# A change to a kernel

A Trainium2 kernel in Tile. Each change is traced through the code before it is run; then its result is given, and at the end why.

## The inputs

From the reference program:

~~~python
kernel_name = 'mk_pixart_seq_d1_seqx_r4_8f379d'
~~~

The reference program's inputs, by name, type and shape:

~~~text
x: float32 [8, 512, 256]
cond_1024: float32 [8, 256]
ctx_1024: float32 [8, 64, 256]
L0_xcond_ln_gamma: float32 [256]
L0_xcond_ln_beta: float32 [256]
L0_xcond_Wq: float32 [256, 256]
L0_xcond_Wk: float32 [256, 256]
L0_xcond_Wv: float32 [256, 256]
L0_xcond_router_W: float32 [768, 3]
L0_xcond_router_b: float32 [3]
L0_xcond_e_w1: float32 [3, 768, 512]
L0_xcond_e_b1: float32 [3, 512]
L0_xcond_e_w2: float32 [3, 512, 256]
L0_xcond_e_b2: float32 [3, 256]
L0_xcond_gate_w1: float32 [768, 256]
L0_xcond_gate_b1: float32 [256]
L0_xcond_gate_w2: float32 [256, 256]
L0_xcond_gate_b2: float32 [256]
L0_xcond_out_w: float32 [256, 256]
L0_xcond_out_b: float32 [256]
~~~

## The kernel

This version passes the check below. Parts that the changes do not touch are left out, as marked.

~~~python
from contextlib import ExitStack
import concourse.bass as bass
import concourse.tile as tile
from concourse import mybir
from concourse.masks import make_identity
from concourse._compat import with_exitstack
F32 = mybir.dt.float32
AF = mybir.ActivationFunctionType
ALU = mybir.AluOpType
AX = mybir.AxisListType
PSUM = bass.MemoryType.PSUM
@with_exitstack
def kernel_body(
    ctx: ExitStack,
    tc: tile.TileContext,
    x: bass.AP,
    cond: bass.AP,
    context: bass.AP,
    ln_gamma: bass.AP,
    ln_beta: bass.AP,
    Wq: bass.AP,
    Wk: bass.AP,
# ... lines 23 to 36 left out
):
    nc = tc.nc
    P = 128
    B, T, H = x.shape
    CT = context.shape[1]
    E, C3, RH = e_w1.shape
    KH = H // P
    NT = T // P
    RC = RH // P
    NE = E * RC
    NCH = NE + H // P
    G0 = E * RH
    R0 = G0 + H
    ED = E - 1
    NP = B // 2
    LN_EPS = 1e-5
    SCALE = float(H) ** -0.5
    const = ctx.enter_context(tc.tile_pool(name="const", bufs=1))
    dram = ctx.enter_context(tc.tile_pool(name="dram", bufs=2, space=bass.MemoryType.DRAM))
    setup = ctx.enter_context(tc.tile_pool(name="setup", bufs=2))
    xpool = ctx.enter_context(tc.tile_pool(name="xpool", bufs=2))
    npool = ctx.enter_context(tc.tile_pool(name="npool", bufs=2))
    work = ctx.enter_context(tc.tile_pool(name="work", bufs=2))
    hpool = ctx.enter_context(tc.tile_pool(name="hpool", bufs=1))
    psum = ctx.enter_context(tc.tile_pool(name="psum", bufs=1, space=PSUM))
    spare = []
    bank_of = {}
    def bank(i, name):
        ps = psum.tile([P, 512], F32, tag=f"b{i}", name=name)
        bank_of[ps.name] = i
        return ps
    def spares(*banks):
        spare[:] = banks
    def misc(name):
        spare.append(spare.pop(0))
        return bank(spare[-1], name)
    spares(4, 6, 7)
    def h_tile(i, g, name):
        return hpool.tile([P, RC, T], F32, tag=f"h{i}{g}", name=name)
    ident = const.tile([P, P], F32, tag="ident", name="ident")
    make_identity(nc, ident)
    eps_t = const.tile([P, 1], F32, tag="eps_t", name="eps_t")
    warm_t = const.tile([P, 1], F32, tag="warm_t", name="warm_t")
    def load_table(func):
        nc.scalar.activation(warm_t, warm_t, func)
    x_sb = {}
    TB = 32
    NH = T // 2
    NJ = NH // TB
    SIDES = [(i, h) for i in range(2) for h in range(2)]
    def side(i, h):
        q = (2 * i + h) * TB
        return slice(q, q + TB)
    def tile_rows(rows, a, h):
        lo = h * NH + a * P
        return rows[lo : lo + P, :].rearrange("(j r) d -> r j d", r=TB)
    def load_x(b):
        x_sb[b] = xpool.tile([P, NT, H], F32, tag="x", name=f"x_{b}")
        j, a = b // 2, b % 2
        if j == 0:
            rows = x[b].rearrange("(t p) d -> p t d", p=P)
            for ts in [slice(t, t + 1) for t in range(NT)] if a == 0 else [slice(0, NT)]:
                nc.sync.dma_start(x_sb[b][:, ts, :], rows[:, ts, :])
            return
        for i, h in SIDES:
            nc.sync.dma_start(x_sb[b][side(i, h), :, :], tile_rows(x[2 * j + i], a, h))
    def load_x_blocks(b):
        S["xb", b] = xpool.tile([P, KH, T], F32, tag="xb", name=f"xb_{b}")
        load_blocks(S["xb", b], x[b])
    def rows_of(w):
        return w.rearrange("(k p) n -> p k n", p=P)
    def pairs_of(w):
        return w.rearrange("(p k) n -> p k n", p=P)
    NX = B * CT // P
    HK = KH * RH
    def scratch(i, g, name):
        return h_tile(i, g, name).rearrange("p r t -> p (r t)")
    def by_k(flat, n):
        return flat.rearrange("p (k n) -> p k n", n=n)
# ... lines 116 to 126 left out
    NL = 2 * P + H
# ... lines 128 to 137 left out
    NR = NE + 5 * KH + E * KH
    anchor = slice(2 * H, 3 * H)
    rb_c = const.tile([ED, 2], F32, tag="rb_c", name="rb_c")
# ... lines 141 to 156 left out
    def load_router():
        rb_rows = router_b.rearrange("(e o) -> e o", o=1)
        nc.gpsimd.dma_start(rw, rows_of(router_W))
        nc.gpsimd.dma_start(rb_c[:, 0:1], rb_rows[1:, :])
        nc.gpsimd.dma_start(rb_c[:, 1:], rb_rows[0:1, :].to_broadcast([ED, 1]))
    rwd = const.tile([P, 3 * KH, ED], F32, tag="rwd", name="rwd")
    w1 = const.tile([P, 2 * KH, R0 + ED], F32, tag="w1", name="w1")
    ws = const.tile([P, 3, R0 // (2 * P), P], F32, tag="ws", name="ws")
    S1, S2, S4 = range(3)
    def load_first(g):
        src, n = (e_w1[g], RH) if g < E else (gate_w1, H)
        cs = slice(g * RH, g * RH + n)
        nc.sync.dma_start(w1[:, KH:, cs], rows_of(src[H : 2 * H, :]))
        nc.sync.dma_start(w1[:, :KH, cs], rows_of(src[:H, :]))
    def load_anchor(g):
        src = e_w1[g] if g < E else gate_w1
        nc.sync.dma_start(wa[g], rows_of(src[anchor, :]))
    def combine(a, sums, add):
        (a11, a12), (a21, a22) = a
        s1, s2, s4 = sums
        add(s1, a21, a22, ALU.add)
        add(s2, s1, a11, ALU.subtract)
        add(a21, a11, a21, ALU.subtract)
        add(s4, a12, s2, ALU.subtract)
    def combine_gate():
        combine(
            [[gw2_sb[:, k, i * P : (i + 1) * P] for k in range(2)] for i in range(2)],
            [gw2s[:, s, :] for s in (S1, S2, S4)],
            nc.gpsimd.tensor_tensor,
        )
    def combine_weights(g):
        n = RH if g < E else H
        qs = slice(g * RH // (2 * P), (g * RH + n) // (2 * P))
        a = w1[:, :KH, g * RH : g * RH + n].rearrange("p k (q i c) -> p k q i c", i=2, c=P)
        combine(
            [[a[:, k, :, i, :] for k in range(2)] for i in range(2)],
            [ws[:, s, qs, :] for s in (S1, S2, S4)],
            nc.gpsimd.tensor_tensor,
        )
    cols = const.tile([P, NR], F32, tag="cols", name="cols")
# ... lines 197 to 202 left out
    QB = 32
    condT = const.tile([P, KH, QB], F32, tag="condT", name="condT")
    nc.gpsimd.memset(condT, 0.0)
    vT = const.tile([P, KH, B * CT], F32, tag="vT", name="vT")
    mr = const.tile([P, KH, B, CT], F32, tag="mr", name="mr")
    nc.gpsimd.memset(rw2, 0.0)
    def router_weights():
        nc.gpsimd.tensor_tensor(
            rwd, rw[:, :, 1:], rw[:, :, 0:1].to_broadcast([P, 3 * KH, ED]), ALU.subtract
        )
        nc.gpsimd.tensor_copy(w1[:, KH:, R0:], rwd[:, KH : 2 * KH, :])
        for m in range(KH):
            nc.gpsimd.tensor_copy(mr[:, m, :, 0], rwd[:, m, 0:1].to_broadcast([P, B]))
        nc.gpsimd.tensor_copy(rw2[:, :, 1], rwd[:, :KH, 1])
        nc.gpsimd.tensor_tensor(rb_c[:, 0:1], rb_c[:, 0:1], rb_c[:, 1:], ALU.subtract)
    gg = const.tile([P, H], F32, tag="gg", name="gg")
    turn = [0]
    def either(name):
        turn[0] += 1
        return bank((1, 2, 0, 3)[turn[0] % 4], name)
    ps_wake = []
    def wake(n):
        if not ps_wake:
            ps_wake.append(misc("ps_wake"))
        zeros = nc.const_aps.tensor(0.0, [P, P], F32)
        for _ in range(n):
            nc.tensor.matmul(ps_wake[0][:, :P], zeros, zeros, start=True, stop=True)
    def small_transposes():
        pt = either("pt_rows")
        nc.tensor.transpose(pt[:, :P], rows, ident)
        nc.vector.tensor_copy(cols, pt[:, :NR])
        nc.gpsimd.tensor_copy(b2T[:, :, :E], b2_c.rearrange("p e k -> p k e"))
        nc.vector.tensor_copy(
            condT[:, :, :B], pt[:, NR : NR + KH * B].rearrange("p (b k) -> p k b", k=KH)
        )
    def context_transposes(d):
        pt = either(f"pt_ctx_{d}").rearrange("p (k b t q) -> p k b t q", k=KH, b=B, t=NX // 2)
        for k in range(KH):
            for t in range(NX // 2):
                nc.tensor.transpose(
                    pt[:, k, :, t, :], ctx_sb[:, d * (NX // 2) + t, k : H : KH], ident
                )
        dst = ctxT.rearrange("p k (b h c) -> p (k b) h c", b=B, h=2)[:, :, d, :]
        src = pt.rearrange("p k b t q -> p (k b) (t q)")
        (nc.scalar.copy if d else nc.vector.tensor_copy)(dst, src)
    def transpose_weights(dst, w_sb, name, evacuate, in_order=False):
        pt = either(f"pt_{name}")
# ... lines 250 to 260 left out
    def project(w_sb, src, evacuate, name, ms=range(KH), parts=1):
        def part(t, h):
            return t.rearrange("p (b h c) -> p b h c", b=B, h=parts)[:, :, h, :]
        for m in ms:
            ps = either(f"ps_{name}_{m}")
            for h in range(parts):
                for k in range(KH):
                    nc.tensor.matmul(
                        part(ps, h), w_sb[:, k, m * P : (m + 1) * P], part(src[:, k, :], h),
                        start=(k == 0 and h == 0), stop=(k == KH - 1), skip_group_check=h > 0,
                    )
            evacuate(m, ps)
    def keep_v(m, ps):
        nc.scalar.copy(vT[:, m, :], ps)
    def join_keys():
        ps = either("ps_kq").rearrange("p (m n) -> p m n", n=H)
        for m in range(KH):
            for k in range(KH):
                nc.tensor.matmul(
                    ps[:, m, :], wkT[:, k, m * P : (m + 1) * P], wqT[:, k, :],
                    start=(k == 0), stop=(k == KH - 1),
                )
        nc.scalar.copy(wkqT, ps)
    def keep_m(m, ps):
        ps = ps.rearrange("p (b c) -> p b c", c=CT)
        first = m0[:, m * B : (m + 1) * B]
        nc.scalar.copy(first, ps[:, :, 0])
        nc.vector.tensor_tensor(
            mr[:, m, :, 1:], ps[:, :, 1:], first.unsqueeze(2).to_broadcast([P, B, CT - 1]), ALU.subtract
        )
    rbias = const.tile([P, NP, ED], F32, tag="rbias", name="rbias")
    def row_half(i):
        return slice(i * CT, (i + 1) * CT)
    rbd = dram.tile([2, NP, ED], F32, tag="rbd", name="rbd")
# ... lines 295 to 308 left out
    def store_router_anchor():
        nc.gpsimd.dma_start(rbd.rearrange("i j e -> e (i j)"), rrow)
    def load_router_column():
        nc.gpsimd.dma_start(
            rw_all.rearrange("p d e -> p (d e)"),
            router_W[:H, :].rearrange("d e -> (d e)").partition_broadcast(P),
        )
        nc.gpsimd.dma_start(gamma_all, ln_gamma.partition_broadcast(P))
    def router_column():
        nc.gpsimd.tensor_tensor(gg, rw_all[:, :, ED], rw_all[:, :, 0], ALU.subtract)
        nc.gpsimd.tensor_tensor(gg, gg, gamma_all, ALU.mult)
    def spread_router_bias():
        for i in range(2):
            nc.gpsimd.dma_start(
                rbias[row_half(i), :, :].rearrange("p j e -> p (j e)"),
                rbd[i].rearrange("j e -> (j e)").partition_broadcast(CT),
            )
    def store_router_rows(j):
        S["vrd", j] = dram.tile([2, ED, CT], F32, tag="vrd", name=f"vrd_{j}")
        for i in range(2):
            nc.gpsimd.dma_start(
                S["vrd", j][i].rearrange("e c -> c e"), S["vw", j][row_half(i), R0:]
            )
    def spread_router_rows(j):
        vrd = S.pop(("vrd", j))
        S["vr", j] = work.tile([P, ED, 2, TB], F32, tag="vr", name=f"vr_{j}", bufs=1)
        for i in range(2):
            nc.gpsimd.dma_start(
                S["vr", j][row_half(i), :, :, :].rearrange("p e g c -> p (e g c)"),
                vrd[i].rearrange("e c -> (e c)").partition_broadcast(CT),
            )
    abias = const.tile([P, NCH, B], F32, tag="abias", name="abias")
    ar = {}
    def anchor_rows(g):
        n = RC if g < E else KH
        ps = (either if g == E else misc)(f"ps_ar_{g}")[:, : n * QB]
        for k in range(KH):
            w = wa[g][:, k, :].rearrange("p (c i f) -> p i c f", i=P // QB, f=QB)
            for i in range(P // QB):
                nc.tensor.matmul(
                    ps[i * QB : (i + 1) * QB, :].rearrange("p (c f) -> p c f", f=QB),
                    condT[:, k, :], w[:, i, :, :], start=(k == 0), stop=(k == KH - 1),
                )
        ar[g] = setup.tile([P, n * QB], F32, tag="ar", name=f"ar_{g}")
        nc.vector.transpose(ar[g], ps)
    def anchor_columns(g):
        n = RC if g < E else KH
        cs = slice(g * RC, g * RC + n)
        nc.vector.tensor_tensor(
            abias[:, cs, :],
            ar[g].rearrange("p (c b) -> p c b", b=QB)[:, :, :B],
            b1_c[:, cs].unsqueeze(2).to_broadcast([P, n, B]),
            ALU.add,
        )
    w2o = const.tile([P, NE, H], F32, tag="w2o", name="w2o")
    w2s = const.tile([P, 3, NE // 2, P], F32, tag="w2s", name="w2s")
    b2o = const.tile([P, KH, E], F32, tag="b2o", name="b2o")
    b2T = const.tile([P, KH, QB], F32, tag="b2T", name="b2T")
    nc.gpsimd.memset(b2T, 0.0)
    ow_sb = const.tile([P, KH, H], F32, tag="ow_sb", name="ow_sb")
    gw2_sb = const.tile([P, KH, H], F32, tag="gw2_sb", name="gw2_sb")
    gw2s = const.tile([P, 3, P], F32, tag="gw2s", name="gw2s")
    w2 = {}
    def load_blocks(dst, src):
        for k in range(dst.shape[1]):
            for i in range(P // TB):
                lo = k * P + i * TB
                nc.sync.dma_start(
                    dst[i * TB : (i + 1) * TB, k, :].rearrange("r (j c) -> r j c", c=TB),
                    src[:, lo : lo + TB].rearrange("(j r) c -> r j c", r=TB),
                )
    def late_scratch():
        scr = scratch(1, 1, "scr_wa")
        wa[1], wa[2] = by_k(scr[:, :HK], RH), by_k(scr[:, HK:], RH)
        scr = scratch(0, 2, "scr_w2")
        w2[0], w2[1] = by_k(scr[:, :HK], RH), by_k(scr[:, HK:], RH)
        scr = scratch(1, 2, "scr_w2T")
        w2[2], w2["T"] = by_k(scr[:, :HK], RH), by_k(scr[:, HK:], RH)
    def load_second(e):
        load_blocks(w2[e], e_w2[e])
    def transpose_second(e):
        for k in range(KH):
            nc.vector.transpose(w2["T"][:, k, :], w2[e][:, k, :])
    def second_layer(e):
        w2T = w2["T"]
        for i in range(0, RC, 2):
            ps = misc(f"ps_w2o_{e}_{i}")
            for d in range(2):
                for k in range(KH):
                    nc.tensor.matmul(
                        ps[:, d * H : (d + 1) * H], w2T[:, k, (i + d) * P : (i + d + 1) * P], ow_sb[:, k, :],
                        start=(k == 0), stop=(k == KH - 1),
                    )
            c = e * RC + i
            nc.scalar.copy(w2o[:, c : c + 2, :].rearrange("p c n -> p (c n)"), ps)
    def combine_second(e):
        a = w2o[:, e * RC : (e + 1) * RC, :].rearrange("p (q k) (i c) -> p q k i c", k=2, i=2)
        combine(
            [[a[:, :, k, i, :] for k in range(2)] for i in range(2)],
            [w2s[:, s, e * RC // 2 : (e + 1) * RC // 2, :] for s in (S1, S2, S4)],
            nc.gpsimd.tensor_tensor,
        )
    def second_bias():
# ... lines 412 to 419 left out
        blocks = setup.tile([P, KH * QB], F32, tag="ar", name="b2b")
# ... lines 421 to 427 left out
    S = {}
    unsummed = []
    def aggregate(most=0):
        while len(unsummed) > most:
            nc.vector.bn_aggr(*unsummed.pop(0))
    def statistics(b, t0, t1):
        j, i = b // 2, b % 2
        if b % 2 == 0 and t0 == 0:
            S["mv", j] = work.tile([P, 2, NT, nc.vector.BN_AGGR_DIM], F32, tag="mv", name=f"mv_{j}")
        for t in range(t0, t1):
            st = work.tile([P, nc.vector.BN_STATS_DIM], F32, tag="st", name=f"st_{b}_{t}")
            nc.vector.bn_stats(st, x_sb[b][:, t, :])
            unsummed.append((S["mv", j][:, i, t, :], st))
            aggregate(1)
    def deviation(b):
        aggregate()
        j, i = b // 2, b % 2
        S["sd", b] = work.tile([P, NT], F32, tag="sd", name=f"sd_{b}")
        nc.scalar.activation(S["sd", b], S["mv", j][:, i, :, 1], AF.Sqrt, bias=eps_t)
    def normalize(b, t0=0, t1=NT):
        mv = S["mv", b // 2][:, b % 2]
        if t0 == 0:
            S["rstd", b] = work.tile([P, NT], F32, tag="rstd", name=f"rstd_{b}")
            nc.vector.reciprocal(S["rstd", b], S["sd", b])
        rstd = S["rstd", b]
        xn = x_sb[b]
        for t in range(t0, t1):
            nc.vector.tensor_scalar(
                xn[:, t, :], x_sb[b][:, t, :], mv[:, t, 0:1], rstd[:, t : t + 1], ALU.subtract, ALU.mult
            )
        S["xn", b] = xn
    def scale_x(dst, k, src, vector):
        if vector:
            nc.vector.tensor_scalar(
                dst, src, gamma_c[:, k : k + 1], beta_c[:, k : k + 1], ALU.mult, ALU.add
            )
        else:
            nc.scalar.activation(
                dst, src, AF.Identity, bias=beta_c[:, k : k + 1], scale=gamma_c[:, k : k + 1]
            )
    def transpose_x(b, banks):
        S["nxT", b] = npool.tile([P, KH, T], F32, tag="nxT", name=f"nxT_{b}")
        for k in range(KH):
            pt = banks[k](f"pt_x_{b}_{k}")
            for t in range(NT):
                nc.tensor.transpose(
                    pt[:, t * P : (t + 1) * P], S["xn", b][:, t, k * P : (k + 1) * P], ident
                )
            scale_x(S["nxT", b][:, k, :], k, pt, b > k)
    def logits(j):
        if ("lg", j) not in S:
            S["lg", j] = work.tile([P, E, NJ], F32, tag="lg", name=f"lg_{j}")
            nc.gpsimd.memset(S["lg", j][:, 0, :], 0.0)
        return S["lg", j]
    def router_part(b, t0=0, t1=NT):
        j, a = b // 2, b % 2
        lg = logits(j)
        junk = work.tile([P, H], F32, tag="pv", name=f"junk_{b}", bufs=1)
        sums = lg[:, 2, a * NT : (a + 1) * NT]
        if j == 0:
            sums = work.tile([P, NT], F32, tag="ls", name=f"ls_{b}")
# ... lines 489 to 498 left out
    def store_x(b):
        j, a = b // 2, b % 2
        if a == 0:
            S["xd", j] = dram.tile([2, T, H], F32, tag="xd", name=f"xd_{j}")
        for i, h in SIDES:
            nc.sync.dma_start(tile_rows(S["xd", j][i], a, h), S["xn", b][side(i, h), :, :])
    def regroup_x(b):
        xg = work.tile([P, KH, T], F32, tag="xg", name=f"xg_{b}", bufs=1)
        load_blocks(xg, S["xd", b // 2][b % 2])
        S["xg", b] = xg
    def transpose_blocks(b):
        xg = S.pop(("xg", b))
        nxT = npool.tile([P, KH, T], F32, tag="nxT", name=f"nxT_{b}")
        S["nxT", b] = nxT
        for k in range(KH):
            nc.vector.transpose(nxT[:, k, :], xg[:, k, :])
            scale_x(nxT[:, k, :], k, nxT[:, k, :], False)
    def combine_x(j, engine, ts=range(4)):
        b11, b21, b12, b22 = (S["nxT", 2 * j + i][:, k, :] for i in range(2) for k in range(KH))
        if 0 in ts:
            S["T", j] = work.tile([P, 3, T], F32, tag="T", name=f"T_{j}", bufs=1)
        t1, t2, t4 = (S["T", j][:, i, :] for i in range(3))
        t3 = b12
        for i, (dst, p, q) in enumerate(((t1, b12, b11), (t2, b22, t1), (t3, b22, b12), (t4, b21, t2))):
            if i in ts:
                engine.tensor_tensor(dst, p, q, ALU.subtract)
    def scores(j):
# ... lines 526 to 536 left out
        w = work.tile([P, 2, NJ, TB], F32, tag="w", name=f"w_{j}", bufs=1)
# ... lines 538 to 542 left out
        mx = work.tile([P, NJ], F32, tag="mx", name=f"mx_{j}")
        nc.vector.tensor_reduce(mx, tokens, AX.XY, ALU.max)
        sm = work.tile([P, NJ], F32, tag="sm", name=f"sm_{j}")
# ... lines 546 to 550 left out
        nmx = work.tile([P, NJ], F32, tag="nmx", name=f"nmx_{j}")
# ... lines 552 to 557 left out
    def sum_weights(j):
        nc.vector.tensor_reduce(
            S["sm", j], S["w", j].rearrange("p g j c -> p j g c"), AX.XY, ALU.add
        )
    def by_token(a):
        return a.unsqueeze(1).unsqueeze(3).to_broadcast([P, 2, NJ, TB])
    def softmax(j):
        w, sm = S["w", j], S.pop(("sm", j))
        rs = work.tile([P, NJ], F32, tag="rs", name=f"rs_{j}")
        nc.vector.reciprocal(rs, sm)
        nc.vector.tensor_tensor(w, w, by_token(rs), ALU.mult)
    def turn_weights(j):
        wT, w = work.tile([P, T], F32, tag="wT", name=f"wT_{j}", bufs=1), S["w", j]
        S["wT", j] = wT
        nc.vector.transpose(wT, w.rearrange("p g j c -> p (g j c)"))
        for i, h in SIDES:
            nc.vector.transpose(
                wT[side(i, 1 - h), h * NH : (h + 1) * NH],
                w[side(i, h), 1 - h, :, :].rearrange("p j c -> p (j c)"),
            )
    def router_logits(j):
        w, lg, vr = S["w", j], S["lg", j], S["vr", j]
        le = work.tile([P, ED, NJ], F32, tag="le", name=f"le_{j}")
        for e in range(ED):
            pv = work.tile([P, 2, NJ, TB], F32, tag="pv", name=f"pv_{j}_{e}", bufs=1)
# ... lines 583 to 592 left out
        mx = work.tile([P, NJ], F32, tag="rmx", name=f"rmx_{j}")
# ... lines 594 to 597 left out
    def router_exp(j):
        S["ex", j] = work.tile([P, E, NJ], F32, tag="ex", name=f"ex_{j}")
        nc.scalar.activation(S["ex", j], S.pop(("lg", j)), AF.Exp)
    pr = const.tile([P, TB], F32, tag="pr", name="pr")
    nc.gpsimd.memset(pr, 0.0)
    def router(j):
        ex = S.pop(("ex", j))
        sm = work.tile([P, NJ], F32, tag="rsm", name=f"rsm_{j}")
        nc.vector.tensor_reduce(sm, ex.rearrange("p e j -> p j e"), AX.X, ALU.add)
        rs = work.tile([P, NJ], F32, tag="rrs", name=f"rrs_{j}")
        nc.vector.reciprocal(rs, sm)
        nc.vector.tensor_tensor(
            pr[:, : E * NJ].rearrange("p (e j) -> p e j", j=NJ),
            ex, rs.unsqueeze(1).to_broadcast([P, E, NJ]), ALU.mult,
        )
    def spread_probabilities(j):
        n = E * NJ
        prT = work.tile([P, TB], F32, tag="prT", name=f"prT_{j}", bufs=1)
        nc.vector.transpose(prT, pr)
        pd = dram.tile([len(SIDES), E * NH], F32, tag="pd", name=f"pd_{j}")
# ... lines 618 to 621 left out
        S["pb", j] = work.tile([P, 2, 2, E, NH], F32, tag="pb", name=f"pb_{j}", bufs=1)
# ... lines 623 to 625 left out
    def by_side(flat):
        return flat.rearrange("p (h t) -> p h t", h=2)
    def value_weights(j, g, copy=nc.scalar.copy, whole=True):
        if ("vw", j) not in S:
            S["vw", j] = work.tile([P, R0 + ED], F32, tag="vw", name=f"vw_{j}", bufs=1)
# ... lines 631 to 633 left out
        for k in range(KH):
# ... lines 635 to 640 left out
            )
        copy(vw, ps)
        if whole and g < E:
            value_differences(j, g)
    def values(j, c=0):
        return S["vw", j] if j < 2 or c >= NE else w1[:, KH + j - 2, :]
    def value_differences(j, g):
        odd = values(j)[CT:, g * RH : (g + 1) * RH]
        odd = odd.rearrange("p (q i c) -> p q i c", i=2, c=P)
        nc.vector.tensor_tensor(odd[:, :, 0, :], odd[:, :, 0, :], odd[:, :, 1, :], ALU.subtract)
    V = {}
    def values_together(e, point):
        def add(dst, a, b):
            nc.gpsimd.tensor_tensor(dst, a, b, ALU.add)
        def sub(dst, a, b):
            nc.gpsimd.tensor_tensor(dst, a, b, ALU.subtract)
        def load(name, k, g):
            nc.sync.dma_start(V[name], e_w1[g][H + k * P : H + (k + 1) * P, :])
        def added(name, k, g):
            nc.gpsimd.dma_start(V[name], e_w1[g][H + k * P : H + (k + 1) * P, :], accum_op=ALU.add)
        def summed(dst, src):
            nc.gpsimd.dma_start(dst, src, accum_op=ALU.add)
        def v(j, k):
            return vT[:, k, j * P : (j + 1) * P]
        def w(k, g):
            return w1[:, KH + k, g * RH : (g + 1) * RH]
        def out(g):
            return S["vw", 1][:, g * RH : (g + 1) * RH]
        def home(tag, *names):
            t = work.tile([P, T], F32, tag=tag, name=f"v_{names[0]}", bufs=2 if tag == "yb" else 1)
            n = len(names)
            for m, name in enumerate(names):
                V[name] = t[:, m * (T // n) : (m + 1) * (T // n)]
            return t
        def pair_of(pool, shape, tag, *names):
            t = pool.tile(shape, F32, tag=tag, name=f"v_{names[0]}").rearrange("p a b -> p (a b)")
            V[names[0]], V[names[1]] = t[:, :T], t[:, T:]
        def multiply(c, lhsT, rhs, n=None):
            if n is not None:
                V[c] = bank(n, f"ps_v{c}")
            product(V[c], lhsT, rhs, start=n is not None)
        def single(c, lhsT, rhs, dst):
            ps = misc(f"ps_v{c}")
            product(ps, lhsT, rhs, start=True)
            nc.scalar.copy(dst, ps)
        def read(c, dst, sign=1):
            if sign > 0:
                nc.scalar.copy(dst, V[c])
            else:
                nc.scalar.mul(dst, V[c], -1.0)
        def vector(dst, c, op):
            nc.vector.tensor_tensor(dst, dst, V[c], op)
        at = e, point
        if at == (0, "A"):
            home("yb", "F1")
            home("r21", "G1")
            load("F1", 1, 0)
            load("G1", 0, 0)
        elif at == (0, "B"):
            added("F1", 1, 1)
        elif at == (1, "S"):
            home("r11", "F3")
            pairs = home("w", "a9", "a1", "a11", "a7").rearrange("p (n c) -> p n c", c=P)
            home("yb", "na4", "na2", "a5", "a3")
            pair_of(xpool, [P, KH, T], "xb", "t5", "t21")
            pair_of(xpool, [P, KH, T], "xb", "t6", "t22")
            home("r12", "t1")
            home("r22", "t31")
            nc.scalar.copy(V["F3"], V["F1"])
            added("F3", 0, 0)
            added("G1", 1, 0)
            every = vT[:, :, P:].rearrange("p k (n c) -> p k n c", c=P)
            add(V["a5"], v(1, 1), v(2, 1))
            sub(pairs[:, :3, :], every[:, 0, :, :], every[:, 1, :, :])
            sub(V["na4"], v(2, 1), v(3, 1))
            sub(V["na2"], V["na4"], v(2, 0))
            sub(V["a3"], V["a1"], V["a11"])
            add(V["a11"], V["a9"], V["a11"])
            add(V["a7"], v(1, 1), v(2, 0))
        elif at == (1, "A"):
            spares(7)
            single("c6", V["a5"], w(1, 2), V["t6"])
        elif at == (1, "B"):
            spares(7, 4, 6)
            multiply("c1", v(3, 1), w(1, 1), 5)
            read("c1", w(1, 1))
        elif at == (1, "C"):
            pair_of(xpool, [P, NT, H], "x", "F5", "Fb")
            pair_of(xpool, [P, NT, H], "x", "G3", "G2")
            load("G2", 1, 0)
            load("G3", 0, 0)
            multiply("c1", V["na2"], V["F3"])
            read("c1", V["t21"], -1)
            single("c5", V["na4"], V["G1"], V["t5"])
            added("F3", 0, 1)
            added("G2", 1, 2)
            added("G3", 0, 2)
        elif at == (1, "D"):
            multiply("c1", V["a1"], V["F1"])
            read("c1", V["t1"], -1)
            t = home("pv", "na8", "na6", "nv2", "na10").rearrange("p (n c) -> p n c", c=P)
            ahead = vT[:, 0, 2 * P :].rearrange("p (n c) -> p n c", c=P)
            nc.scalar.mul(t[:, 2:, :], ahead, -1.0)
            sub(t[:, :2, :], t[:, 2:, :], v(1, 0).unsqueeze(1).to_broadcast([P, 2, P]))
            sub(V["na10"], V["na10"], V["a9"])
        elif at == (1, "D late"):
            multiply("c1", V["a3"], w(0, 0))
            read("c1", w(1, 0), -1)
        elif at == (1, "E"):
            nc.scalar.copy(V["Fb"], V["G2"])
            added("Fb", 0, 0)
            summed(V["t1"], V["t5"])
            summed(V["t21"], V["t5"])
            added("G3", 0, 1)
        elif at == (2, "A"):
            nc.scalar.copy(V["F5"], V["F3"])
            added("F5", 0, 2)
            added("Fb", 0, 2)
        elif at == (2, "C"):
            nc.sync.dma_start(w(0, 0), V["t1"])
            multiply("c3", V["nv2"], V["F3"], 6)
            read("c3", V["t31"])
            summed(V["t21"], V["t31"])
        elif at == (2, "D"):
            multiply("c3", V["a7"], V["F5"])
            read("c3", V["t22"])
            added("F5", 1, 2)
            summed(V["t22"], V["t6"])
        elif at == (2, "E"):
            S["vw", 1] = work.tile([P, R0 + ED], F32, tag="vw", name="vw_1", bufs=1)
            V["G5"] = work.tile([P, 3, T], F32, tag="T", name="v_G5", bufs=1)[:, 0, :]
            multiply("c3", V["na8"], w(0, 2))
            read("c3", out(0))
            read("c3", out(2), -1)
        elif at == (E, "begin"):
            spares(4)
            nc.scalar.copy(V["G5"], V["Fb"])
            added("G5", 0, 1)
            multiply("c4", v(3, 0), w(0, 1), 7)
            vector(w(1, 1), "c4", ALU.add)
            nc.scalar.mul(w(0, 1), V["t21"], -1.0)
        elif at == (E, "P1"):
            multiply("c2", v(1, 1), V["F5"], 6)
            vector(out(2), "c2", ALU.add)
            read("c2", w(0, 2), -1)
            summed(w(0, 2), V["t22"])
        elif at == (E, "P5"):
            multiply("c2", V["na6"], V["Fb"])
            read("c2", out(1))
            multiply("c4", V["na10"], V["G5"])
            vector(out(0), "c2", ALU.subtract)
            vector(out(1), "c4", ALU.subtract)
        elif at == (E, "P6"):
            spares(4, 6)
            multiply("c4", V["a9"], V["G3"])
            vector(out(0), "c4", ALU.add)
        elif at == (E, "P2"):
            multiply("c4", V["a11"], V["G2"])
            nc.vector.tensor_tensor(w(1, 2), w(1, 0), V["c4"], ALU.add)
            nc.scalar.mul(w(1, 2), w(1, 2), -1.0)
    GROUPS = (NE // 2, *range(NE // 2))
    PAIRS = [(1 + 2 * e, 2 + 2 * e) for e in range(E)]
    Z_BANKS = ((5, 7), (0, 2), (5, 7))
    U, Z, Y = {}, {}, {}
    last_half, finished = {}, {}
    def product(ps, lhsT, rhs, start=False):
        return nc.tensor.matmul(ps, lhsT, rhs, start=start, stop=True, skip_group_check=not start)
    def half_product(ps, lhsT, rhs, half, start=False):
        prior_half, prior = last_half.get(ps.name, (half, None))
        if prior_half == half or start:
            ins = product(ps, lhsT, rhs, start)
        else:
            tag = bank_of[ps.name]
            if tag not in finished:
                finished[tag] = [tc.alloc_semaphore(f"half_{tag}"), 0]
            finished[tag][1] += 1
            prior.then_inc(finished[tag][0])
            group = f"half_{tag}_{finished[tag][1]}"
            tc.add_to_no_dep_group(group, prior.ins)
            tc.no_tile_sem_insts.add(prior.ins.name)
            nc.tensor.wait_ge(*finished[tag])
            ins = product(ps, lhsT, rhs, start)
            tc.declare_fence(ins.ins, group=group)
        last_half[ps.name] = half, ins
    def read_bank(ps):
        last_half.pop(ps.name, None)
    def fresh(j, e):
        for n, y, z in zip(PAIRS[e], (4, 6), Z_BANKS[e]):
            Y[n], Z[n] = bank(y, f"ps_y_{j}_{n}"), bank(z, f"ps_z_{j}_{n}")
    def evidence(j, groups, W=None):
        todo = []
        for n, new in groups:
            c = 2 * GROUPS[n]
            for i, ps in ((0, Y[n] if new else U[n]), (1, Z[n])):
                todo.append((ps, i, c + (i if new else 1 - i), new))
        if W is not None:
            c = 2 * GROUPS[0]
            todo[:0] = [(Y[0], 0, c, False), (Z[0], 1, c, False)]
            todo[4:4] = [(U[0], 0, c + 1, False), (W, 1, c + 1, True)]
        for ps, i, c, start in todo:
            half = slice(i * CT, (i + 1) * CT)
            product(ps, values(j, c)[half, c * P : (c + 1) * P], S["wT", j][half, :], start=start)
    def chunk(n, i, d):
        if n == 0:
            return S["hg", i, d]
        c = 2 * GROUPS[n] + d
        return S["h", i, c // RC][:, c % RC, :]
    def silu(j, n, i, d, src=None):
        c = 2 * GROUPS[n] + d
        h = chunk(n, i, d)
        nc.scalar.activation(
            h, h if src is None else src, AF.Silu, bias=abias[:, c, 2 * j + i : 2 * j + i + 1]
        )
    def add(n, i, d, part):
        h = chunk(n, i, d)
        nc.vector.tensor_tensor(h, h, part, ALU.add)
    def keep_part(n, i, d, part):
        nc.scalar.copy(chunk(n, i, d), part)
    def hidden(j, q, k, i):
        return S["h", i, 2 * q // RC][:, (2 * q + k) % RC, :]
# ... lines 861 to 864 left out
        def a(k, d):
            return w1[:, k, (c + d) * P : (c + d + 1) * P]
# ... lines 867 to 876 left out
    def nx_product(j, n, which, start=False):
        product(*nx_operands(j, n, which), start=start)
    late = []
    def weigh_early(n):
        late.append((n, 0, 0))
    def weigh_rest(n):
        late.extend(((n, 1, 1), (n, 0, 1), (n, 1, 0), (n, None, None)))
    def weigh(j, most):
        for m, i, d in late[:most]:
            weigh_chunk(j, m, i, d)
        del late[:most]
    def weigh_chunk(j, m, i, d):
        q = GROUPS[m]
        if d is None:
            b12 = hidden(j, q, 0, 1)
            nc.vector.tensor_tensor(b12, b12, hidden(j, q, 0, 0), ALU.subtract)
        else:
            h = by_side(hidden(j, q, d, i))
            nc.vector.tensor_tensor(h, h, S["pb", j][:, i, :, 2 * q // RC, :], ALU.mult)
    def gate_layer(j, steps):
        n = 0
        for i in range(2):
            for k in range(KH):
                S["hg", i, k] = hpool.tile([P, T], F32, tag=f"hg{i}{k}", name=f"hg_{2 * j + i}_{k}")
        U[n], Z[n], Y[n] = (bank(i, f"ps_{u}_{j}_{n}") for i, u in ((0, "u"), (2, "z"), (3, "y")))
        nx_product(j, n, 1, True)
        keep_part(n, 0, 0, U[n])
        if j == 0:
            anchor_columns(E)
            anchor_columns(0)
        spares(7, 5)
        nx_product(j, n, 5, True)
        keep_part(n, 1, 1, Z[n])
        for step in steps.get("gate first", ()):
            step()
        nx_product(j, n, 2, True)
        nx_product(j, n, 6)
        keep_part(n, 1, 0, U[n])
        for step in steps.get("gate early", ()):
            step()
        nx_product(j, n, 3)
        for step in steps.get("gate", ()):
            step()
        nx_product(j, n, 7)
        add(n, 1, 1, U[n])
        for step in steps.get("gate end", ()):
            step()
        if j:
            return
        W = bank(1, f"ps_w_{j}")
        fresh(j, 0)
        evidence(j, [(m, True) for m in PAIRS[0]], W=W)
        add(n, 0, 0, Y[n])
        add(n, 1, 0, Z[n])
        add(n, 1, 1, W)
        silu(j, n, 0, 0)
    def finish_groups(j, groups):
        for n in groups:
            silu(j, n, 0, 1, U[n])
            if n:
                add(n, 1, 0, Z[n])
    def finish_odd(j, groups):
        for n in groups:
            silu(j, n, 1, 0)
    def expert_layer(j, e, steps):
        a, b = PAIRS[e]
        def run(point):
            for step in steps.get((e, point), ()):
                step()
        if e:
# ... lines 947 to 1007 left out
    SLOTS = (
        "Y.0 W.0 | vw",
        "P2.2 P5.2 | r a00.0",
        "P1.1 Z.1 | w11.0 s00.0 s11.0",
        "P4.0 Z.2 | st0.0",
        "U.0 P1.1 | st0.1 st0.2",
        "P5.2 Z.0 | k00.1 st0.3",
        "P1.2 P4.0 | k11.2 a10.0",
        "P2.3 P5.1 | st1.0 s10.0 st1.1 s01.0",
        "Y.2 P1.2 | st1.2",
        "P2.1 V.2 | st1.3 k00.2 g0 dev",
        "P6.1 P2.2 | g1",
        "P1.3 P3.2 | a00.2",
        "P6.2 P6.1 | g2 g3",
        "P3.2 P1.3 | k10.1 nm0.0",
        "Y.1 P5.3 | nm0.1 k00.3 nm0.2",
        "P5.1 Z.3 | nm0.3 xd0 s00.2 nm1.0 nm1.1",
        "Y.3 P6.2 | k11.1 nm1.2 nm1.3 xd1 xb0 xg xb1",
        "P7.1 P2.1 | w00.2 k10.2 lg0.0",
        "P5.3 P2.3 | a10.2",
        "P6.3 P7.1 | a00.1 s10.2 a00.3 k11.3",
        "P7.2 V.1 | a11.1 s00.1",
        "P1.4 P6.3 | w10.2 s00.3 w00.1",
        "Y.4 P7.2 | s11.1 w00.3 k10.3",
        "P1.6 P1.4 | a11.2",
        "U.1 P3.3 | w11.1 s11.2 lg0.1 k00.4",
        "P4.1 V.3 | w11.2",
        "U.2 P1.6 | lg0.2 lg0.3",
        "P4.2 P4.1 | lg1.0 k00.6 lg1.1",
        "P6.4 P3.1 | s01.1 lg1.2 lg1.3",
        "P7.3 P4.2 | w01.1",
        "P3.1 P6.4 | df.2 s01.2",
        "P6.6 P7.3 | w01.2 k10.4 a10.1",
        "P3.3 P5.6 | a11.3 s10.1",
        "P1.5 P6.6 | a10.3 s11.3 w10.1",
        "P7.4 Z.6 | s10.3 w11.3 k10.6",
        "P2.4 P1.5 | w10.3",
        "P4.3 P5.5 | df.1 k00.5 df.3",
        "U.3 P2.4 |",
        "P5.6 Z.5 | a00.4",
        "P6.5 P4.3 | s00.4 k11.6 w00.4",
        "P7.6 Z.4 | s01.3",
        "P5.5 P6.5 | w01.3",
        "P2.5 P7.6 | k10.5 k11.5",
        "Y.5 P3.6 | a11.6",
        "Y.6 P7.4 | s11.6 w11.6",
        "P7.5 P5.4 |",
        "P4.6 V.5 |",
        "P5.4 P7.5 |",
        "U.6 P3.5 | k11.4 a11.5",
        "P2.6 V.6 | a11.4 s11.5 s11.4 w11.5",
        "P3.5 P2.5 | w11.4",
        "P4.5 V.4 | a10.5",
        "U.5 P2.6 | a00.5 s10.5 s00.5",
        "U.4 P3.4 | w10.5 a00.6",
        "P4.4 P4.5 | w00.5 s00.6",
# ... lines 1064 to 1066 left out
    LATE = (
# ... lines 1068 to 1071 left out
    HOME = {
# ... lines 1073 to 1076 left out
    def half_layers(j):
        W = {}
        banks_of = {"U": U, "V": Z, "Y": Y, "Z": Z, "W": W}
        def target(kind, n):
            role = kind[0] if kind[0] != "P" else nx_role(kind)
            dst = banks_of[role]
            key = f"{'Z' if role == 'V' else role}.{n}"
            fresh_ = (n or role == "W") and (j, key) not in opened
            if fresh_:
                opened.add((j, key))
                dst[n] = bank(HOME[key], f"ps_{key[0].lower()}_{j}_{n}")
            return dst, fresh_
        def nx_role(kind):
            return {"2": "Y", "3": "Z", "5": "Z"}.get(kind[1], "U")
        def half(token, k):
            kind, n = token.split(".")
            n = int(n)
# ... lines 1094 to 1118 left out
        def step(token):
# ... lines 1120 to 1137 left out
            if kind[0] == "k":
                part = Z[n] if d and i else U[n]
                keep_part(n, i, d, part)
                read_bank(part)
            elif kind == "w11" and not n:
                add(n, 1, 1, W[0])
                read_bank(W[0])
            elif kind[0] == "w":
                weigh_chunk(j, n, i, d)
            elif kind[0] == "a":
                part = {(0, 0): Y, (1, 1): U, (1, 0): Z}[i, d][n]
                add(n, i, d, part)
                read_bank(part)
            elif kind == "s01":
                silu(j, n, 0, 1, U[n])
                read_bank(U[n])
# ... lines 1154 to 1159 left out
        for slot in SLOTS:
            products, steps = slot.split("|")
            for k, token in enumerate(products.split()):
                half(token, k)
            for token in steps.split():
                step(token)
        S["late", j] = [lambda t=tokens: [step(x) for x in t.split()] for tokens in LATE]
    gate_sums = {}
    def gate_differences(j, steps=range(4)):
        (b11, b12), (b21, b22) = [[S["hg", i, k] for i in range(2)] for k in range(2)]
        if 0 in steps:
            gate_sums[j] = [
                work.tile([P, T], F32, tag=tag, name=f"g_{name}_{j}", bufs=n)
                for name, tag, n in (("t2", "r21", 1), ("t3", "yb", 2), ("t4", "yb", 2))
            ]
        t2, t3, t4 = gate_sums[j]
        todo = ((b12, b12, b11), (t2, b22, b12), (t3, t2, b11), (t4, b21, t2))
        for n in steps:
            dst, p, m = todo[n]
            nc.vector.tensor_tensor(dst, p, m, ALU.subtract)
    def outputs(j, steps):
        last = j == NP - 1
        def run(point):
            for step in steps.get(point, ()):
                step()
        hg = [[S["hg", i, k] for i in range(2)] for k in range(2)]
        (b11, b12), (b21, b22) = hg
        gw = [[gw2_sb[:, k, i * P : (i + 1) * P] for k in range(2)] for i in range(2)]
        def scratch_x(tag):
            return work.tile([P, T], F32, tag=tag, name=f"g_{tag}_{j}", bufs=1)
        def gate(k, i, src, part=None):
            if part is not None:
                nc.vector.tensor_tensor(hg[k][i], src, part, ALU.add)
                src = hg[k][i]
            nc.scalar.activation(hg[k][i], src, AF.Sigmoid, bias=gb2_c[:, k : k + 1])
# ... lines 1195 to 1202 left out
        finish()
        nc.scalar.copy(g1, u)
        nc.scalar.copy(g22, z)
        spares(6, 7, 4)
        product(y, gw[0][1], b21, start=True)
        product(u, gw2s[:, S2, :], t2)
        nc.scalar.copy(g2, u)
        finish_silu()
        gate(0, 0, g1, y)
# ... lines 1212 to 1214 left out
        gate(1, 1, g22, u)
        run("begin")
        weigh_last()
        run("gate")
        NQ = NE // 2
        pb = S["pb", j]
        def a(q, i, k):
            return w2o[:, 2 * q + k, i * P : (i + 1) * P]
        def experts(ps, lhs, k, i, start=False, point=None):
            for q in range(NQ):
                if point is not None and q == NQ // 2:
                    run(point)
                product(ps, lhs(q), hidden(j, q, k, i), start=start and q == 0)
        def combo(s):
            return lambda q: w2s[:, s, q, :]
        def subtract(dst, other):
            (k, i), (k2, i2), (k3, i3) = dst, *other
            for e in range(E):
                d, p, m = (
                    S["h", ii, e].rearrange("p (q k) t -> p q k t", k=2)[:, :, kk, :]
                    for kk, ii in ((k, i), (k2, i2), (k3, i3))
                )
                nc.vector.tensor_tensor(d, p, m, ALU.subtract)
        def bias_sum(role, i, row):
            r = work.tile([P, T], F32, tag=role, name=f"{role}_{j}", bufs=1)
            nc.scalar.activation(
                by_side(r), pb[:, row, :, 1, :], AF.Identity, bias=b2o[:, i, 0:1],
                scale=b2o[:, i, 1:2],
            )
            for e in range(2, E):
                nc.vector.scalar_tensor_tensor(
                    by_side(r), pb[:, row, :, e, :], b2o[:, i, e : e + 1], by_side(r), ALU.mult, ALU.add
                )
            return r
        def keep(r, ps):
            nc.vector.tensor_tensor(r, r, ps, ALU.add)
        def store(yb, i, row, ts, queues):
            rows_out = out[2 * j + row, ts, :].rearrange("(j r) c -> r j c", r=TB)
            for m in range(P // TB):
                lo = i * P + m * TB
                queues[m % len(queues)].dma_start(
                    rows_out[:, :, lo : lo + TB],
                    yb[m * TB : (m + 1) * TB, ts].rearrange("r (j c) -> r j c", c=TB),
                )
        def finish(r, ps, i, row):
            yb = work.tile([P, T], F32, tag="yb", name=f"yb_{2 * j + row}_{i}")
            nc.vector.tensor_tensor(r, r, ps, ALU.add)
            nc.vector.tensor_tensor(r, r, S["hg", row, i], ALU.mult)
            nc.vector.transpose(yb, r)
            nc.gpsimd.tensor_tensor(yb, yb, S["xb", 2 * j + row][:, i, :], ALU.add)
            store(yb, i, row, slice(0, T), (nc.sync,))
        def finish_early(r, i, row):
            xb = S["xb", 2 * j + row][:, i, :]
            yb = work.tile([P, T], F32, tag="yb", name=f"yb_{2 * j + row}_{i}")
            nc.vector.transpose(yb, xb)
            nc.vector.tensor_tensor(r, r, S["hg", row, i], ALU.mult)
            nc.vector.tensor_tensor(r, r, yb, ALU.add)
        def gated(ps, i, row, ts):
            g = S["hg", row, i][:, ts]
            nc.vector.tensor_tensor(g, ps, g, ALU.mult)
            return g
        def finish_late(r, ps, i, row):
            g = gated(ps, i, row, slice(0, T))
            nc.vector.tensor_tensor(r, r, g, ALU.add)
            nc.vector.transpose(g, r)
            store(g, i, row, slice(0, T), (nc.sync,))
# ... lines 1281 to 1288 left out
        keep(r11, u)
        run("P1")
        experts(z, combo(S1), 0, 1, start=True)
        subtract((0, 1), ((1, 1), (0, 1)))
        keep(r22, z)
        subtract((0, 0), ((0, 1), (0, 0)))
        run("P5")
        experts(u, combo(S2), 0, 1)
        keep(r12, u)
        run("P6")
        if j + 1 < NP:
            experts(y, lambda q: a(q, 0, 1), 1, 0, start=True, point="P2 half")
            finish(r11, y, 0, 0)
            run("P2")
            subtract((0, 1), ((1, 0), (0, 1)))
            experts(u, lambda q: a(q, 1, 0), 0, 0)
# ... lines 1305 to 1313 left out
        def turn_rest(r):
            rest = work.tile([P, 2, NT, P], F32, tag="xg", name="rest", bufs=1)
            for n, part in enumerate((S["hg", 0, 0], r)):
                pt = misc(f"pt_rest_{n}")
                for t in range(NT):
                    ts = slice(t * P, (t + 1) * P)
                    nc.tensor.transpose(pt[:, ts], part[:, ts], ident)
                nc.scalar.copy(rest[:, n, :, :].rearrange("p t c -> p (t c)"), pt)
            return rest
        def token_experts(ps, t):
            for q in range(NQ):
                product(ps, hidden(j, q, 1, 0)[:, t * P : (t + 1) * P], a(q, 0, 1), start=q == 0)
        def finish_rows(y, rest, ps, t, queue):
            nc.vector.tensor_tensor(y, ps, rest[:, 0, t, :], ALU.mult)
            nc.vector.tensor_tensor(y, y, rest[:, 1, t, :], ALU.add)
            queue.dma_start(out[2 * j, t * P : (t + 1) * P, :P], y)
# ... lines 1330 to 1342 left out
        y = work.tile([P, NT, P], F32, tag="yb", name="y_rows")
        for t in range(NT):
            finish_rows(y[:, t, :], rest, tokens[t], t, nc.sync if t % 2 else nc.scalar)
    with tc.manual_schedule(engines=None):
# ... lines 1347 to 1351 left out
        for d in range(2):
            half = slice(d * NX // 2, (d + 1) * NX // 2)
            nc.sync.dma_start(ctx_sb[:, half, :], ctx_rows[:, half, :])
        nc.sync.dma_start(wv_sb, pairs_of(Wv))
        load_table(AF.Sqrt)
# ... lines 1357 to 1364 left out
        transpose_weights(wkT, wk_sb, "wk", nc.vector.tensor_copy)
        transpose_weights(wqT, wq_sb, "wq", nc.scalar.copy, True)
        wake(1)
        context_transposes(0)
# ... lines 1369 to 1408 left out
        for j in range(NP):
            within, between = {}, {}
            def put(where, n, step, *args):
                where.setdefault(n, []).append(lambda: step(*args))
            if j == 0:
                for e, points in enumerate(("AB", "SABCDE", "ACDE")):
                    for point in points:
                        put(within, (e, point), values_together, e, point)
                put(within, "gate first", value_weights, 0, 0, nc.scalar.copy, False)
                put(within, "gate early", value_differences, 0, 0)
                put(within, "gate early", value_weights, 0, 1, nc.scalar.copy, False)
                put(within, "gate", load_table, AF.Silu)
                put(within, (0, "S"), combine_x, 0, nc.vector, (3,))
# ... lines 1422 to 1445 left out
                put(within, (1, "B"), combine_second, 1)
                put(within, (1, "C"), transpose_second, 2)
                put(within, (1, "C"), anchor_columns, 2)
                put(within, (1, "D"), second_layer, 2)
                put(within, (1, "D"), combine_second, 2)
                put(within, (1, "D"), values_together, 1, "D late")
            if j == 0:
                put(within, (2, "A"), gate_differences, 0)
            if j + 1 < NP:
                b0, b1 = 2 * j + 2, 2 * j + 3
                if j + 2 < NP:
                    put(between, "begin" if j else "P7", load_x, b0 + 2)
                    put(between, "begin" if j else "P7", load_x, b1 + 2)
                if j == 0:
                    put(between, "P6", load_x_blocks, 0)
                    put(between, "P6", load_x_blocks, 1)
                if j == 0:
                    for b in (b0, b1):
                        put(within, (0, "D"), statistics, b, 0, NT)
                    for b in (b0, b1):
                        put(within, (1, "S"), deviation, b)
                    for b in (b0, b1):
                        put(within, (1, "S"), normalize, b)
                        put(within, (1, "S"), store_x, b)
                    put(within, (1, "C"), regroup_x, b0)
                    put(within, (1, "B"), router_part, b0)
                    put(within, (1, "B"), router_part, b1)
                put(between, "begin", transpose_blocks, b0)
                put(between, "gate", regroup_x, b1)
                put(between, "begin", value_weights, j + 1, E)
                put(between, "begin", store_router_rows, j + 1)
                put(between, "begin", spread_router_rows, j + 1)
                put(between, "P5", transpose_blocks, b1)
                put(between, "P2 half", scores, j + 1)
                put(between, "P2 half", combine_x, j + 1, nc.gpsimd)
                put(between, "P7", softmax, j + 1)
                put(between, "P7", turn_weights, j + 1)
                put(between, "P7", router_logits, j + 1)
                if j:
                    put(between, "P5", value_differences, j + 1, 0)
                    put(between, "P3", value_differences, j + 1, 2)
                else:
                    put(between, "P7", value_differences, 1, 0)
                    put(between, "P3", value_differences, 1, 2)
                put(between, "P3", router_exp, j + 1)
            if j == 0:
                for point in ("begin", "P1", "P5", "P6", "P2"):
                    put(between, point, values_together, E, point)
            gate_layer(j, within)
            if j:
                half_layers(j)
            else:
                for e in range(E):
                    expert_layer(j, e, within)
            outputs(j, between)
_INS = ["x", "cond_1024", "ctx_1024"] + [
    "L0_xcond_" + n
    for n in (
        "ln_gamma", "ln_beta", "Wq", "Wk", "Wv", "router_W", "router_b", "e_w1", "e_b1", "e_w2",
        "e_b2", "gate_w1", "gate_b1", "gate_w2", "gate_b2", "out_w", "out_b",
    )
]
_OUTS = [((8, 512, 256), "float32")]
def kernel(**inputs):
    import numpy as _np
    import concourse.bacc as _bacc
    import concourse.tile as _tile
    from concourse import mybir as _mybir
    from concourse.bass_utils import run_bass_kernel_spmd as _run
    nc = _bacc.Bacc("TRN2", target_bir_lowering=False, num_devices=1)
    arrays, args = {}, []
    for name in _INS:
        a = _np.ascontiguousarray(inputs[name])
        arrays[f"in_{name}_dram"] = a
        args.append(nc.dram_tensor(f"in_{name}_dram", a.shape, _mybir.dt.from_np(a.dtype), kind="ExternalInput").ap())
    for i, (shape, dtype) in enumerate(_OUTS):
        dt = _mybir.dt.from_np(_np.dtype(dtype))
        args.append(nc.dram_tensor(f"out_{i}_dram", shape, dt, kind="ExternalOutput").ap())
    with _tile.TileContext(nc) as tc:
        kernel_body(tc, *args)
    r = _run(nc, [arrays], core_ids=[0])
    got = tuple(r.results[0][f"out_{i}_dram"] for i in range(len(_OUTS)))
    return got[0]
~~~

## The check

Each version is built for the chip and then run in the instruction-level simulator with its race detector on. The run must end, and the outputs must be finite and agree with the reference within bounds. A version can fail by a data race, a semaphore race, a deadlock, NaN or inf, wrong values, a read of memory that it has not written, or a refusal by the build. The simulator fills memory that was never written with NaN and refuses most reads of bytes that still belong to an earlier tile. Tile gives a tile its slot at its first write; tiles of one tag take their slots in the order in which the code first writes them, while other ready work may be reordered; a deadlock over slots is found when the kernel is built.

## Change 1, to the kernel above

~~~diff
--- before.py
+++ after.py
@@ -706,11 +706,11 @@
             pair_of(xpool, [P, KH, T], "xb", "t6", "t22")
             home("r12", "t1")
             home("r22", "t31")
+            add(V["a5"], v(1, 1), v(2, 1))
             nc.scalar.copy(V["F3"], V["F1"])
             added("F3", 0, 0)
             added("G1", 1, 0)
             every = vT[:, :, P:].rearrange("p k (n c) -> p k n c", c=P)
-            add(V["a5"], v(1, 1), v(2, 1))
             sub(pairs[:, :3, :], every[:, 0, :, :], every[:, 1, :, :])
             sub(V["na4"], v(2, 1), v(3, 1))
             sub(V["na2"], V["na4"], v(2, 0))
@@ -771,10 +771,12 @@
             V["G5"] = work.tile([P, 3, T], F32, tag="T", name="v_G5", bufs=1)[:, 0, :]
             multiply("c3", V["na8"], w(0, 2))
             read("c3", out(0))
-            read("c3", out(2), -1)
+            nc.vector.tensor_scalar_mul(out(2), V["c3"], -1.0)
         elif at == (E, "begin"):
             spares(4)
             nc.scalar.copy(V["G5"], V["Fb"])
+            nc.scalar.copy(V["na8"], V["a9"])
+            nc.scalar.copy(V["nv2"], V["a11"])
             added("G5", 0, 1)
             multiply("c4", v(3, 0), w(0, 1), 7)
             vector(w(1, 1), "c4", ALU.add)
@@ -784,18 +786,18 @@
             vector(out(2), "c2", ALU.add)
             read("c2", w(0, 2), -1)
             summed(w(0, 2), V["t22"])
-        elif at == (E, "P5"):
+        elif at == (E, "P6"):
             multiply("c2", V["na6"], V["Fb"])
             read("c2", out(1))
             multiply("c4", V["na10"], V["G5"])
             vector(out(0), "c2", ALU.subtract)
             vector(out(1), "c4", ALU.subtract)
-        elif at == (E, "P6"):
             spares(4, 6)
-            multiply("c4", V["a9"], V["G3"])
+        elif at == (E, "P2 half"):
+            multiply("c4", V["na8"], V["G3"])
             vector(out(0), "c4", ALU.add)
         elif at == (E, "P2"):
-            multiply("c4", V["a11"], V["G2"])
+            multiply("c4", V["nv2"], V["G2"])
             nc.vector.tensor_tensor(w(1, 2), w(1, 0), V["c4"], ALU.add)
             nc.scalar.mul(w(1, 2), w(1, 2), -1.0)
     GROUPS = (NE // 2, *range(NE // 2))
@@ -1489,7 +1491,7 @@
                     put(between, "P3", value_differences, 1, 2)
                 put(between, "P3", router_exp, j + 1)
             if j == 0:
-                for point in ("begin", "P1", "P5", "P6", "P2"):
+                for point in ("begin", "P1", "P6", "P2 half", "P2"):
                     put(between, point, values_together, E, point)
             gate_layer(j, within)
             if j:
~~~

### Trace

1. Hunks, in order.
 - (1,"S"): `add(V["a5"], v(1, 1), v(2, 1))` moves ahead of the F3 copy and the two accumulating DMAs. It touches tag "yb" and vT.
 - (2,"E"): the negated read of c3 into out(2) moves from ScalarE to VectorE. It touches bank 6 and tag "vw".
 - (E,"begin"): two ScalarE copies, a9 to na8 and a11 to nv2. They touch tags "w" and "pv".
 - The old "P5" body now runs at "P6", followed by `spares(4, 6)`. It touches banks 6 and 7 and vw_1.
 - The a9·G3 product moves to "P2 half" and reads na8. The "P2" product reads nv2.
 - The point list becomes begin, P1, P6, P2 half, P2.

2. Move of a5. `home("yb", "na4", "na2", "a5", "a3")` comes before it, so the name exists. "yb" has two slots: F1 holds one and this tile takes the other. Is the order of first writes within the tag changed? F1 was loaded at (0,"A"), so v_na4 is still second. vT is complete long before. GpSimd now does the add before it issues `added("F3", 0, 0)`, which waits for the F3 copy, and the add needs nothing from that DMA.

3. `nc.vector.tensor_scalar_mul(out(2), V["c3"], -1.0)`. It has one PSUM input, an SBUF fp32 output and an immediate, with shapes [128,512] to [128,512]. This is legal, and negation is exact. ScalarE also reads bank 6 for out(0), and reads of one bank by two engines collide; Tile serializes same-bank pairs of two engines. The next tile of bank 6 is c2 at P1, which must now wait for the VectorE read too.

4. Can VectorE block for ever at (2,"E")? vw_1 has one slot, last used by vw_0, and `read("c3", out(0))` on ScalarE already takes it at the same point. VectorE now also waits for readers of vw_0. A cycle would need an access of vw_0 after this point, such as a PE read that depends on later VectorE work. The body of expert_layer is left out. The printed point creates `S["vw", 1]` only once expert work is at its last point, and no printed line reads vw_0 afterwards.

5. Copies at begin. A slice is T/4 = 128 columns in both `home("w", "a9", "a1", "a11", "a7")` and `home("pv", "na8", "na6", "nv2", "na10")`, so shapes match. Are the old values dead? na8 is last read by `multiply("c3", V["na8"], w(0, 2))` at (2,"E"). nv2 is read on PE by `multiply("c3", V["nv2"], V["F3"], 6)` at (2,"C") and on GpSimd to form na8 and na10 at (1,"D"). All come before begin, and Tile tracks these as WAR. a9 and a11 were written at (1,"S") and nothing rewrites them.

6. Values of c4. `product(V[c], lhsT, rhs, start=n is not None)` makes c4 a running sum in bank 7. Old sequence: v30·w at begin, na10·G5 then out(1) minus c4, a9·G3 then out(0) plus c4, a11·G2 then w(1,2). The new sequence keeps these reads and products interleaved identically, with equal operand values. c2: v11·F5 at P1, then na6·Fb, then reads into out(1) and out(0), also unchanged. out(0) still gets c3, minus c2, plus c4 in the same order, so the later point is harmless.

7. Life of bank 6. c2 now lives across `experts(u, combo(S2), 0, 1)`. The spares are (4) from begin until P6, and `spares(4, 6)` follows the c2 reads, so misc cannot ask for bank 6 sooner. u was already in use alongside c2 from P1. Bank 7 was live until P2 before the change.

8. Sources of the delayed products. G5 sits in tag "T", whose next tile T_1 comes from combine_x at "P2 half", after P6. Fb and G3 are in "x", next loaded at P7. The P6 xb loads replace t5/t21 and t6/t22, last used at begin and P1. None is overtaken.

9. Tags "w" and "pv" at "P2 half". The callbacks run as scores(1), combine_x(1), then c4. scores takes w_1. Formerly w_1 waited for the a11 product at P2; now it waits only for the begin copies, (2,"D") and earlier, which are all issued before. "pv" stays live until P2; its printed next writer is router_logits at P7. Had scores used "pv", its VectorE work could wait for the nv2 product, which waits for the c4 add queued behind scores: a cycle. Lines of scores are left out; the printed ones take w, mx, sm and nmx, not pv. The call site of P7 is also left out.

10. Does "P2 half" run? It runs when `q == NQ // 2` for j = 0. c4 lands between products of y, in another bank, so y's accumulation bits stay. vw_1's out(0) is finished before value_differences(1, 0), placed at P7.

11. Weighing. No certain fault was found. The riskiest access is the late read of na8 and nv2 from "pv", closed as far as printed by router_logits standing at P7. Smaller doubts are the VectorE wait on vw_0 and the unseen bodies. The forecast is a pass.

Verdict before the run: it passes the check (chance of passing: 80 in 100).

### Result

The version passed the check.

## Why change 1 passed

A near version deadlocked:

~~~text
DeadlockException: Deadlock detected!
Tile ps_vw_1_3_981 (needed by I-982, InstMatmult from kernel.py::635) is waiting for a slot of tag 'b6' of pool 'psum' (bufs=1); all of that tag's slots are held by ps_vc3_921.
Tile xb_0_1072 (needed by I-1073, InstDMACopy from kernel.py::376) is waiting for a slot of tag 'xb' of pool 'xpool' (bufs=2); all of that tag's slots are held by v_t5_688, v_t6_689.
If the tiles on a line above must be live at the same time, raise bufs= for their tag or give some of them another tag.
  line 1526, in kernel: with _tile.TileContext(nc) as tc:
~~~

From that version to this one:

~~~diff
--- before.py
+++ after.py
@@ -772,7 +772,7 @@
             multiply("c3", V["na8"], w(0, 2))
             read("c3", out(0))
+            nc.vector.tensor_scalar_mul(out(2), V["c3"], -1.0)
         elif at == (E, "begin"):
             spares(4)
-            read("c3", out(2), -1)
             nc.scalar.copy(V["G5"], V["Fb"])
             nc.scalar.copy(V["na8"], V["a9"])
~~~

The easiest place to break was the last read of c3, which sits in bank 6. `outputs` sets `spares(6, 7, 4)` before `run("begin")`. At "begin", `value_weights, j + 1, E` is put before `values_together`, so it runs ahead of `spares(4)`; the message shows its tile ps_vw_1_3 waiting for the slot of b6. In this version `nc.vector.tensor_scalar_mul(out(2), V["c3"], -1.0)` stands at (2,"E"), before any of that, so ps_vc3 is released in time.

The near version instead had `read("c3", out(2), -1)` after `spares(4)` at (E,"begin"). That is a ScalarE read behind `copy(vw, ps)`, whose default is `nc.scalar.copy`. The matmul into ps_vw_1_3 waits for ps_vc3's slot, the copy waits for the matmul, and the release waits behind the copy. This is the first line of the message.

The second line likely follows from it: xb_0 waits for the v_t5 and v_t6 tiles, and `nc.scalar.mul(w(0, 1), V["t21"], -1.0)` is in the same blocked stretch of ScalarE work.

The rule, one slot per bank tag released only after its last reader, comes from the code (`bufs=1`) and the message.

On a chip. No chip run of this version is shown, and a pass in the simulator leaves that open.

The trace in hindsight. The forecast was right, but the deciding risk was not closed. Step 3 is false in "The next tile of bank 6 is c2 at P1": the message shows ps_vw_1_3 asking for b6 while ps_vc3 holds it, at "begin". Step 7 is false in "The spares are (4) from begin until P6": they are 6, 7, 4 when "begin" starts, and become 4 only in its last callback. Step 5 is false in "on GpSimd to form na8 and na10": the first `sub` at (1,"D") forms na8 from nv2 and na6 from the initial na10, and na10 is then formed from itself minus a9; the conclusion that nv2 is dead by "begin" still holds. Step 6 recounts correctly, and step 9 rightly sees that w_1 no longer depends on the P2 product. Steps 4 and 9 rested partly on left-out bodies (expert_layer, scores), step 8 on the unprinted place of P7; the pass settles their deadlock doubts for the build.

To carry over. When the last read of a tile in a one-slot PSUM tag moves, list every callback at the new point in the order it was put, with the bank list in force, and check that none takes that bank and queues its evacuation ahead of the read on the same engine.
